# A change to a kernel

A Trainium2 kernel in Tile for eight cores. Each change is traced through the code before it is run; then its result is given, and at the end why.

## The inputs

From the reference program:

~~~python
kernel_name = 'mk_sandwich_d1_jaxref_r4_9863d5'
~~~

The reference program's inputs, by name, type and shape, before any split over the cores:

~~~text
L0_attn_hidden_states: bfloat16 [2, 2048, 1024]
L0_attn_w_qkv: bfloat16 [1536, 1024]
L0_attn_b_qkv: bfloat16 [1536]
L0_attn_w_dense: bfloat16 [1024, 1024]
L0_attn_b_dense: bfloat16 [1024]
L0_ffn_W_base: bfloat16 [1024, 1024]
L0_ffn_b_base: bfloat16 [1024]
L0_ffn_W_router: bfloat16 [8, 1024]
L0_ffn_A: bfloat16 [8, 16, 1024]
L0_ffn_B: bfloat16 [8, 1024, 16]
~~~

## The kernel

This version passes the check below. Parts that the changes do not touch are left out, as marked.

~~~python
import functools
import itertools
import numpy as np
import ml_dtypes
from concourse import mybir
import concourse.bass as bass
from concourse.masks import make_identity
ACT = mybir.ActivationFunctionType
ALU = mybir.AluOpType
F32 = mybir.dt.float32
BF = mybir.dt.bfloat16
ALL8 = ("core_a", "core_b", "hbm")
EPS = 1e-5
SM_SCALE = 1.0 / 32.0
PACE = 0.54
AHEAD = 8
WARM = 0.35
SAFE_LO, SAFE_HI = 1e-25, 1e25
def input_shard_spec():
    return {
        "L0_attn_hidden_states": ("core_a", None, None),
        "L0_attn_w_qkv": (None, ALL8),
        "L0_attn_w_dense": (None, ("core_a", "core_b")),
        "L0_ffn_W_base": (None, ALL8),
        "L0_ffn_W_router": (None, ALL8),
        "L0_ffn_A": (None, None, ALL8),
        "L0_ffn_B": (None, ALL8, None),
    }
def _rope_table():
    inv = (1.0 / 1000000.0 ** (np.arange(0, 32, 2, dtype=np.float32) / 32)).astype(np.float32)
    d = np.arange(128) % 32
    tab = np.zeros((4, 128, 2, 512), np.float32)
    for c in range(4):
        tok = ((4 * np.arange(8)[:, None] + c) * 64 + np.arange(64)[None, :]).reshape(-1).astype(np.float32)
        ang = (tok[None, :] * inv[d % 16][:, None]).astype(np.float32)
        tab[c, :, 0] = np.cos(ang)
        tab[c, :, 1] = np.where(d < 16, -1.0, 1.0)[:, None] * np.sin(ang)
    return tab.reshape(4, 128, 2, 4, 128).transpose(0, 1, 3, 2, 4).astype(ml_dtypes.bfloat16)
def _consts():
    t = np.zeros((128, 320), np.float32)
    for k in range(128):
        t[k, k] = 1.0
        t[k, 128 + (k ^ 16)] = 1.0
        t[k, 256 + k % 64 + 1 : 320] = -1e30
    return t.astype(ml_dtypes.bfloat16)
def _select():
    t = np.zeros((16, 8, 128), np.float32)
    for g in range(8):
        t[g, g] = 1.0
        t[8 + g, g] = 1.0
    return t.astype(ml_dtypes.bfloat16)
def kernel(tc, ins, outs):
# ... lines 53 to 59 left out
    G = [list(range(8))]
# ... lines 61 to 69 left out
    VG = nc.dram_tensor("vgather", [8, 9, 64, 264], BF)
    OB = [nc.dram_tensor("ogather%d" % t, [8, 128, 1024], BF) for t in range(2)]
    OA = [nc.dram_tensor("oagain%d" % t, [8, 128, 1024], BF) for t in range(4)]
    with (
        tc.tile_pool(name="const", bufs=1) as cst,
        tc.tile_pool(name="wts", bufs=1) as wts,
        tc.tile_pool(name="work", bufs=2) as wk,
        tc.tile_pool(name="pp", bufs=6) as ppool,
        tc.tile_pool(name="small", bufs=3) as sm,
        tc.tile_pool(name="psS", bufs=2, space=bass.MemoryType.PSUM) as psS,
        tc.tile_pool(name="psV", bufs=2, space=bass.MemoryType.PSUM) as psV,
        tc.tile_pool(name="psO", bufs=1, space=bass.MemoryType.PSUM) as psO,
    ):
        WKV = wts.tile([128, 8, 512], BF, name="WKV")
        WQ = wts.tile([128, 8, 1024], BF, name="WQ")
        WD = wts.tile([128, 8, 1024], BF, name="WD")
        WF = wts.tile([128, 8, 1288], BF, name="WF")
        KG = wts.tile([128, 72, 2, 64], BF, name="KG")
        KGv = KG[:].rearrange("p (r b) h k -> p r b (h k)", r=8)
        FL = wts.tile([128, 8, 16], BF, name="FL")
        shared = [WKV[:], WQ[:], WD[:], WF[:], KG[:], FL[:], VG[:]] + [o[:] for o in OB + OA]
        with tc.collective(replica_groups=G, shared_outs=shared, sems=22) as cc:
            sems = list(cc.sems)
            def bcast(dst, src, pattern, *acq):
                s = sems.pop(0)
                inc = cc.remote_dma_broadcast_einops(dst, src, remote_sem=s, repeat=pattern)
                cc.wait_inc(s, inc, acquire=list(acq))
            warm_in = cst.tile([1, 8], F32, name="warm_in")
            ctab = cst.tile([128, 320], BF, name="ctab")
            ident, perm, cmask = ctab[:, 0:128], ctab[:, 128:256], ctab[:, 256:320]
            w_nat = wts.tile([96, 16, 128], BF, tag="nat", name="w_nat")
# ... lines 101 to 106 left out
            xt = wts.tile([128, 4, 1024], BF, name="xt")
            xv = x_in[0].rearrange("(t jj c i) f -> c jj i t f", c=4, i=64, jj=2)
            def load_x(lo, hi):
                for jj in range(2):
                    nc.sync.dma_start(
                        out=xt[jj * 64 : jj * 64 + 64, lo:hi, :],
                        in_=xv[bass.ds(c_sp, 1), jj, :, lo:hi].rearrange("c i t f -> (c i) t f"),
                    )
            zero = cst.tile([64, 264], BF, name="zero")
# ... lines 116 to 119 left out
            brow = cst.tile([12, 128], BF, name="brow")
# ... lines 121 to 123 left out
            bv = cst.tile([1, 256], BF, name="bv")
# ... lines 125 to 128 left out
            ones1 = cst.tile([1, 128], BF, name="ones1")
            nc.gpsimd.memset(ones1[:], 1.0)
            onesb = cst.tile([128, 128], BF, name="onesb")
            nc.gpsimd.memset(onesb[:], 1.0)
            euler = cst.tile([128, 1], F32, name="euler")
            nc.gpsimd.memset(euler[:], float(np.e))
            mhalf = cst.tile([128, 1], F32, name="mhalf")
            nc.gpsimd.memset(mhalf[:], -0.5)
            iota8 = cst.tile([128, 8], F32, name="iota8")
# ... lines 138 to 140 left out
            def banks(*tags):
                turn = itertools.cycle(tags)
                def get(dt_, n):
                    tag = next(turn)
                    t_ = (psV if tag == "acc" else psO).tile([128, 512], F32, tag=tag, name="p_" + tag)
                    return t_[:].bitcast(dt_)[:, :n] if dt_ != F32 else t_[:, :n]
                get.skip = lambda: next(turn)
                return get
            bank_a, bank_b, bank_all = banks("oA"), banks("oB"), banks("oA", "oB", "acc", "acc")
            def stage(n):
                return wk.tile([128, 1288], BF, tag="stage", name="stage", bufs=3)[:, :n]
            order = tc.manual_schedule()
            order.__enter__()
            def warm(n, pool=psV, tag="acc"):
                ps = pool.tile([128, 512 if pool is psV else 1024], F32, tag=tag, name="warm")
                for _ in range(n):
                    nc.tensor.matmul(ps[:, 0:320], lhsT=ident, rhs=ctab[:], start=True, stop=True)
            ptw = [None, None]
            for e in (1, 0):
                ptw[e] = psS.tile([128, 1024], F32, tag="S", name="ptw")[:].bitcast(BF)[:, 0:1024]
# ... lines 161 to 175 left out
            rope = cst.tile([128, 4, 2, 128], BF, name="rope")
            def load_rope(lo, hi):
                nc.sync.dma_start(
                    out=rope[:, lo:hi], in_=rope_dram[bass.ds(c_sp, 1), :, lo:hi].rearrange("c p t s i -> (c p) t s i")
                )
            def behind(src_, *dsts):
                for dst in dsts:
                    nc.vector.tensor_scalar(out=dst, in0=src_, scalar1=0.0, scalar2=None, op0=ALU.mult)
# ... lines 184 to 186 left out
            biasT = cst.tile([128, 10], F32, name="biasT")
# ... lines 188 to 196 left out
            def rstd_of(mv):
                r = sm.tile([128, 1], F32, tag="rstd", name="rstd")
                ve = sm.tile([128, 1], F32, tag="ve", name="ve")
                nc.vector.tensor_scalar(out=ve[:], in0=mv[:, 1:2], scalar1=EPS, scalar2=None, op0=ALU.add)
                nc.gpsimd.tensor_tensor(out=r[:], in0=ve[:], in1=mhalf[:], op=ALU.pow)
                return r
            def stats():
                return sm.tile([128, 2, 6], F32, tag="st", name="st")
            def moments(st):
                mv = sm.tile([128, 2], F32, tag="mv", name="mv")
                nc.vector.bn_aggr(out=mv[:], in_=st[:].rearrange("p a b -> p (a b)"))
                return mv[:, 0:1], rstd_of(mv)
            def scaled(dst, src, mr):
                nc.vector.tensor_scalar(
                    out=dst, in0=src, scalar1=mr[0], scalar2=mr[1][:], op0=ALU.subtract, op1=ALU.mult
                )
            def half(n):
                return slice(n * 512, n * 512 + 512)
            def transposed(dst, src, pt, act=False):
                for n in range(2):
                    for k in range(4 * n, 4 * n + 4):
                        nc.tensor.transpose(pt[:, k * 128 : k * 128 + 128], src[:, k * 128 : k * 128 + 128], ident)
                    if act:
                        d = dst[:, 4 * n : 4 * n + 4].rearrange("p k c -> p (k c)")
                        if n == 0:
                            nc.scalar.copy(out=d, in_=pt[:, half(n)])
                        else:
                            nc.vector.tensor_copy(out=d, in_=pt[:, half(n)])
                if not act:
                    nc.vector.tensor_copy(out=dst.rearrange("p k c -> p (k c)"), in_=pt)
            class Rope:
                def __init__(self, dst3, ps, bias_cols, nblk, t, act):
                    self.dst3, self.ps, self.nblk, self.t = dst3, ps, nblk, t
                    self.qb = wk.tile([128, 512], BF, tag="qb", name="qb")[:, : 128 * nblk]
# ... lines 231 to 243 left out
                def blocks(self, a):
                    return a.rearrange("p (b t) -> p b t", b=self.nblk)
                def turn(self):
                    nblk = self.nblk
                    qs = wk.tile([128, 512], BF, tag="qs", name="qs", bufs=1)[:, : 128 * nblk]
                    nc.vector.stream_shuffle(out=qs, in_=self.qb, mask=[d ^ 16 for d in range(32)])
                    t1 = wk.tile([128, 512], BF, tag="t1", name="t1", bufs=1)[:, : 128 * nblk]
                    t2 = wk.tile([128, 512], BF, tag="t2", name="t2", bufs=1)[:, : 128 * nblk]
                    cos = rope[:, self.t, 0].unsqueeze(1).broadcast_to([128, nblk, 128])
                    sin = rope[:, self.t, 1].unsqueeze(1).broadcast_to([128, nblk, 128])
                    nc.vector.tensor_tensor(out=self.blocks(t1), in0=self.blocks(self.qb), in1=cos, op=ALU.mult)
                    nc.vector.tensor_tensor(out=self.blocks(t2), in0=self.blocks(qs), in1=sin, op=ALU.mult)
                    four = lambda a: a.rearrange("p (b j q) -> p b j q", b=nblk, j=2)
                    nc.vector.tensor_tensor(out=self.dst3, in0=four(t1), in1=four(t2), op=ALU.add)
# ... lines 258 to 269 left out
            KX = wts.tile([128, 2, 2, 64], BF, name="KX")
            VX56 = wts.tile([128, 264], BF, name="VX56")
            VX7 = wts.tile([128, 264], BF, name="VX7")
            def norm_stats(t):
                st = stats()
                for n in range(2):
                    nc.vector.bn_stats(out=st[:, n, :], in_=xt[:, t, half(n)])
                return moments(st)
            def norm_scale(t, mr):
                xn = wk.tile([128, 1024], BF, tag="xnx", name="xnx", bufs=1)
                scaled(xn[:], xt[:, t, :], mr)
                return xn
            def norm_turn(t, xn, ps, act=False):
                xT = wts.tile([128, 8, 128], BF, name="xnT%d" % t)
                transposed(xT[:], xn[:], ps(BF, 1024), act)
                xnT[t] = xT
            def piece(t, ps, act=False):
# ... lines 287 to 298 left out
                kown = wk.tile([128, 2, 2, 64], BF, tag="kown", name="kown")
# ... lines 300 to 317 left out
                vown = wk.tile([128, 8, 33], BF, tag="vown", name="vown")
# ... lines 319 to 331 left out
            def gather_k(t):
                kd = wts.tile([128, 2, 2, 4, 64], BF, name="Kd%d" % t)
                for r in range(4):
                    nc.vector.tensor_copy(out=kd[:, :, :, r, :], in_=KG[:, bass.ds(src_dv[r] + 2 * t, 2)])
                for i in range(2):
                    Kd[2 * t + i] = kd[:, i]
                if t < 2:
                    nc.vector.tensor_copy(
                        out=KX[:, :, t, :],
                        in_=KG[:, bass.ds((b4_dv + 3) * 9 + 2 + 2 * t, 1)].rearrange("p b h k -> p (b h) k"),
                    )
            def gather_v(t):
                vd = wts.tile([128, 2, 2, 264], BF, name="Vd%d" % t)
# ... lines 345 to 357 left out
            bd_b = cst.tile([128, 1024], BF, name="bd_b")
            bb_b = cst.tile([128, 1024], BF, name="bb_b")
            nat = {}
            def load_tail():
                both = wts.tile([128, 2, 1024], BF, tag="nat", name="both")
# ... lines 363 to 371 left out
                a_nat = nat["a_nat"] = wts.tile([128, 128], BF, name="a_nat")
                nc.sync.dma_start(out=a_nat[:], in_=A_in[:, :, :].rearrange("e r d -> (e r) d"))
                r_nat = nat["r_nat"] = wts.tile([8, 128], BF, name="r_nat")
                nc.sync.dma_start(out=r_nat[:], in_=W_router[:, :])
                bb_nat = nat["bb_nat"] = wts.tile([128, 8, 16], BF, name="bb_nat")
# ... lines 377 to 379 left out
            def tail_weights(ps):
# ... lines 381 to 383 left out
                for n in range(8):
                    nc.tensor.transpose(
                        pt[:, n * 128 : n * 128 + 128], wd_nat[:, n].rearrange("p k d -> p (k d)"), ident
                    )
                nc.vector.tensor_copy(out=md, in_=pt)
# ... lines 389 to 393 left out
                for n in range(8):
                    nc.tensor.transpose(pt[:, n * 128 : n * 128 + 128], wb_nat[:, n], ident)
                nc.vector.tensor_copy(out=mf[:, 0:1024], in_=pt)
                yield 0.5
                pt = ps(BF, 1024)
                nc.tensor.transpose(pt[:, 0:128], a_nat[:], ident)
                nc.tensor.transpose(pt[:, 128:136], r_nat[:], ident[0:8, 0:8])
                nc.tensor.transpose(pt[:, 136:264], bb_nat[:].rearrange("p e r -> p (e r)"), ident)
                nc.vector.tensor_copy(out=mf[:, 1024:1288], in_=pt[:, 0:264])
                yield 0.2
                bcast(WF[:], mf, "R p f -> S p R f", WF[:])
            QT = [wts.tile([128, 2, 2, 4, 64], BF, name="QT%d" % t) for t in range(4)]
            def project_half(t, h, ps, act=False):
                bank = ps(F32, 512)
                for blk in range(4):
                    c0 = (h * 4 + blk) * 128
                    for k in range(8):
                        nc.tensor.matmul(
                            bank[:, blk * 128 : blk * 128 + 128],
                            lhsT=WQ[:, k, c0 : c0 + 128],
                            rhs=xnT[t][:, k, :],
                            start=(k == 0),
                            stop=(k == 7),
                        )
                    yield 0.53
                turn = Rope(QT[t][:, :, h].rearrange("p j b q -> p b j q"), bank, biasT[:, 4 * h : 4 * h + 4], 4, t, act)
                turn.turn()
                turned.add((t, h))
            PX = [wts.tile([128, 1024], BF, name="PX%d" % u) for u in range(2)]
            REC = wts.tile([128, 16, 8], F32, name="REC")
            ctxT = {}
            def attention(slots, maxima=None):
                todo = []
                step = 0
                def flush(upto):
                    while todo and todo[0][0] <= upto:
                        todo.pop(0)[1]()
                for j in slots:
                    t, jj = j // 2, j % 2
                    if jj == 0:
                        ctxT[t] = wk.tile([128, 8, 128], BF, tag="ctxT", name="ctxT", bufs=4)
                    yield ("slot", j)
                    mrow = maxima(j) if maxima is not None else None
                    for u in range(2):
                        tiles = [(j, 0), (j, 1)] + [(i, a) for i in range(max(0, j - 3), j) for a in range(2)]
                        if j == 5 or j == 7:
                            tiles.append("x")
                        if j == 6:
                            tiles.append("x6")
                        grp = Group(j, u, len(tiles))
                        diag = None
                        for n, tl in enumerate(tiles):
                            if tl == "x6" and mrow is None:
                                part = (PX[u][64:128], VX56[64:128])
                            else:
                                part = scores(j, u, tl, mrow)
                                step += 1
                            last = n == len(tiles) - 1
                            if n == 0:
                                diag = part
                            else:
                                todo.append((step + 2, functools.partial(grp.weigh, *part)))
                            if last:
                                todo.append((step + 2, functools.partial(grp.weigh, *diag)))
                                todo.append((step + 2, grp.normalise))
                                todo.append((step + (4 if u and jj else 6), grp.transpose))
                            if mrow is not None or tl != "x6" and step % 2 == 0:
                                yield None
                                flush(step)
                                grp.pad()
                flush(step + 9)
            def scores(j, u, tl, mrow):
                t, jj = j // 2, j % 2
                q = QT[t]
                S = psS.tile([128, 1024], F32, tag="S", name="S")
                krows = slice(0, 128)
                if mrow is not None and tl == "x" and j == 5:
                    krows = slice(0, 64)
                elif tl == "x6":
                    krows = slice(64, 128)
                for h in range(2):
                    for bk in range(2):
                        r = 2 * u + bk
                        rows, low = slice(32 * r, 32 * r + 32), slice(32 * r, 32 * r + 16)
                        o = S[:, bk * 512 + h * 256 : bk * 512 + h * 256 + 256]
                        rhs = q[rows, jj, h].rearrange("p b q -> p (b q)")
                        if tl == "x" and j == 5 or tl == "x6":
                            mine = slice(64, 128) if tl == "x6" else slice(0, 64)
                            nc.tensor.matmul(o[mine], lhsT=KX[rows, h, 0, :], rhs=rhs, start=True, stop=True)
                            if mrow is None:
                                rhs6 = QT[3][rows, 0, h].rearrange("p b q -> p (b q)")
                                nc.tensor.matmul(o[64:128], lhsT=KX[rows, h, 0, :], rhs=rhs6, start=True, stop=True)
                        elif tl == "x":
                            nc.tensor.matmul(
                                o, lhsT=KX[rows, h].rearrange("p n k -> p (n k)"), rhs=rhs, start=True, stop=True
                            )
                        else:
                            i, a = tl
                            lk = Kd[i][rows, h, 2 * a : 2 * a + 2, :].rearrange("p r k -> p (r k)")
                            nc.tensor.matmul(o, lhsT=lk, rhs=rhs, start=True, stop=True)
                        if mrow is not None:
                            for p in range(2):
                                g = bk * 4 + h * 2 + p
                                nc.tensor.matmul(
                                    S[krows, g * 128 : g * 128 + 128],
# ... lines 499 to 504 left out
                if mrow is not None:
                    nc.vector.tensor_scalar(
                        out=S[krows, :], in0=S[krows, :], scalar1=2000.0, scalar2=None, op0=ALU.min
                    )
                if tl == "x" and j == 5 and mrow is None:
                    P = PX[u]
                elif tl == (j, 0):
                    P = ppool.tile([128, 1024], BF, tag="Pd", name="Pd", bufs=2)
                else:
                    P = ppool.tile([128, 1024], BF, tag="P", name="P")
                nc.scalar.activation(out=P[krows, :], in_=S[krows, :], func=ACT.Exp, scale=SM_SCALE)
                if tl == (j, 0):
                    nc.gpsimd.affine_select(
                        out=P[0:64, :],
                        in_=P[0:64, :],
                        pattern=[[0, 16], [1, 64]],
                        compare_op=ALU.is_ge,
                        fill=0.0,
                        base=0,
                        channel_multiplier=-1,
                    )
                if tl == "x" and j == 5:
                    return P[0:64], VX56[0:64]
                if tl == "x6":
# ... lines 529 to 532 left out
            class Group:
                def __init__(self, j, u, count):
                    self.j, self.u, self.count, self.n = j, u, count, 0
                    self.bank = None
                def allocate(self):
                    if self.bank is None:
                        self.bank = psV.tile([128, 512], F32, tag="acc", name="acc")
                        self.acc = self.bank[:, 0:264].rearrange("p (g d) -> p g d", g=8)
                def weigh(self, P, V):
                    self.allocate()
                    for h in range(2):
                        for bk in range(2):
                            kv = 4 * h + 2 * self.u + bk
                            for p in range(2):
                                c0 = bk * 512 + h * 256 + p * 128
                                nc.tensor.matmul(
                                    self.acc[:, h * 4 + bk * 2 + p, :],
                                    lhsT=P[:, c0 : c0 + 128],
                                    rhs=V[:, kv * 33 : kv * 33 + 33],
                                    start=(self.n == 0 and h == 0 and bk == 0 and p == 0),
                                    stop=(self.n == self.count - 1),
                                    skip_group_check=True,
                                )
                    self.n += 1
                    weighed[0] += 1
                def pad(self):
                    n = int((2 * WARM + 0.2 * (2 - weighed[0]) - spent[0]) / 0.0625)
                    spent[0], weighed[0] = 0.0, 0
                    if SEL[0] is not None:
                        return
                    self.allocate()
                    for _ in range(n):
                        nc.tensor.matmul(
                            self.bank[:, 392:512], lhsT=ident, rhs=ctab[:, 0:120], start=False, stop=True, skip_group_check=True
                        )
                def normalise(self):
                    rec = REC[:, 2 * self.j + self.u, :].unsqueeze(2)
                    nc.vector.reciprocal(out=rec, in_=self.acc[:, :, 32:33])
                    self.cn = wk.tile([128, 8, 32], BF, tag="cn", name="cn")
                    nc.vector.tensor_tensor(
                        out=self.cn[:], in0=self.acc[:, :, 0:32], in1=rec.broadcast_to([128, 8, 32]), op=ALU.mult
                    )
                def transpose(self):
                    t, jj = self.j // 2, self.j % 2
                    pt = self.bank[:, 264:392].bitcast(BF)
                    cf = self.cn[:].rearrange("p g d -> p (g d)")
                    for h in range(2):
                        nc.tensor.transpose(pt[:, h * 128 : h * 128 + 128], cf[:, h * 128 : h * 128 + 128], ident)
                    dst = ctxT[t][:].rearrange("p (h u e) t -> p u h e t", h=2, u=2)[:, self.u]
                    nc.vector.tensor_copy(
                        out=dst[:, :, :, jj * 64 : jj * 64 + 64], in_=pt.rearrange("p (h e q) -> p h e q", h=2, e=2)
                    )
                    done.add((self.j, self.u))
            done, SEL, spent, weighed = set(), [None], [0.0], [0]
            def row_maxima(j):
                t, jj = j // 2, j % 2
                out_ = []
                for u in range(2):
                    mneg = sm.tile([128, 8], F32, tag="mneg", name="mneg")
                    for bk in range(2):
                        rows = slice(32 * (2 * u + bk), 32 * (2 * u + bk) + 32)
                        one = slice(rows.start, rows.start + 1)
                        for h in range(2):
                            for p in range(2):
                                g = bk * 4 + h * 2 + p
                                lq = QT[t][rows, jj, h, 2 * p : 2 * p + 2, :].rearrange("p e q -> p (e q)")
                                S = psS.tile([128, 1024], F32, tag="S", name="S")
                                win = list(range(max(0, j - 3), j + 1))
                                for n, i in enumerate(win):
                                    o = S[:, n * 256 : n * 256 + 256]
                                    rk = Kd[i][rows, h, :, :].rearrange("p r k -> p (r k)")
                                    nc.tensor.matmul(o, lhsT=lq, rhs=rk, start=True, stop=False)
                                    nc.tensor.matmul(o, lhsT=onesb[one], rhs=VM[i][one], start=False, stop=True)
                                    if i == j:
                                        nc.tensor.matmul(
                                            o[:, 0:64], lhsT=ident, rhs=cmask, start=False, stop=True, skip_group_check=True
                                        )
                                m2 = sm.tile([128, 2], F32, tag="m2", name="m2")
                                nc.vector.tensor_reduce(
                                    out=m2[:, 0:1], in_=S[:, 0 : 256 * len(win)], axis=mybir.AxisListType.X, op=ALU.max
                                )
                                if j >= 5:
                                    n0, vm = {5: (1, VMX[:, 0:64]), 6: (1, VMX[:, 64:128]), 7: (2, VMX[:, 128:256])}[j]
                                    o = bank_a(F32, 64 * n0)
                                    rk = KX[rows, h, 0:n0, :].rearrange("p n k -> p (n k)")
                                    nc.tensor.matmul(o, lhsT=lq, rhs=rk, start=True, stop=False)
                                    nc.tensor.matmul(o, lhsT=onesb[one], rhs=vm[one], start=False, stop=True)
                                    nc.vector.tensor_reduce(out=m2[:, 1:2], in_=o, axis=mybir.AxisListType.X, op=ALU.max)
                                    nc.vector.tensor_tensor(out=m2[:, 0:1], in0=m2[:, 0:1], in1=m2[:, 1:2], op=ALU.max)
                                nc.vector.tensor_scalar(
                                    out=mneg[:, g : g + 1], in0=m2[:, 0:1], scalar1=-1.0, scalar2=None, op0=ALU.mult
                                )
                    mhl = sm.tile([128, 4, 2, 16], BF, tag="mhl", name="mhl", bufs=1)
                    nc.vector.memset(mhl[:], 0.0)
                    neg4 = mneg[:].unsqueeze(1).broadcast_to([128, 4, 8])
                    nc.vector.tensor_copy(out=mhl[:, :, 0, 0:8], in_=neg4)
                    nc.vector.tensor_tensor(out=mhl[:, :, 0, 8:16], in0=neg4, in1=mhl[:, :, 0, 0:8], op=ALU.subtract)
                    pt = bank_b(BF, 128)
                    nc.tensor.transpose(pt, mhl[:].rearrange("p r e g -> p (r e g)"), ident)
                    mT = sm.tile([128, 128], BF, tag="mT", name="mT", bufs=2)
                    nc.vector.tensor_copy(out=mT[:], in_=pt)
                    out_.append(mT)
                return out_
            def route(hp):
                lg = sm.tile([128, 136], F32, tag="lg", name="lg", bufs=2)
                nc.vector.tensor_copy(out=lg[:], in_=hp)
                mx = sm.tile([128, 8], F32, tag="mx", name="mx")
                ix = sm.tile([128, 8], mybir.dt.uint32, tag="ix", name="ix")
                nc.vector.max_with_indices(mx[:], ix[:], lg[:, 128:136])
                df = sm.tile([128, 1], F32, tag="df", name="df")
                nc.vector.tensor_tensor(out=df[:], in0=mx[:, 1:2], in1=mx[:, 0:1], op=ALU.subtract)
                ee = sm.tile([128, 1], F32, tag="ee", name="ee")
                nc.gpsimd.tensor_tensor(out=ee[:], in0=euler[:], in1=df[:], op=ALU.pow)
                ixf = sm.tile([128, 2], F32, tag="ixf", name="ixf")
                nc.vector.tensor_copy(out=ixf[:], in_=ix[:, 0:2])
                yield ("gap", 2)
                ep = sm.tile([128, 1], F32, tag="ep", name="ep")
                nc.vector.tensor_scalar(out=ep[:], in0=ee[:], scalar1=1.0, scalar2=0.5, op0=ALU.add, op1=ALU.mult)
                ww = sm.tile([128, 2], F32, tag="ww", name="ww")
                nc.vector.reciprocal(out=ww[:, 0:1], in_=ep[:])
                nc.vector.tensor_tensor(out=ww[:, 1:2], in0=ww[:, 0:1], in1=ee[:], op=ALU.mult)
                g1 = sm.tile([128, 8], F32, tag="g1", name="g1")
                g2 = sm.tile([128, 8], F32, tag="g2", name="g2")
# ... lines 656 to 661 left out
                hw = sm.tile([128, 128], BF, tag="hw", name="hw", bufs=2)
# ... lines 663 to 669 left out
            def post(t, fin, ps_):
                y = wk.tile([128, 1024], BF, tag="y", name="y")
# ... lines 672 to 682 left out
                yn = wk.tile([128, 1024], BF, tag="yn", name="yn")
                scaled(yn[:], y[:], mr)
                x1 = wk.tile([128, 1024], BF, tag="x1", name="x1")
# ... lines 686 to 692 left out
                xn = wk.tile([128, 1024], BF, tag="xn", name="xn")
                scaled(xn[:], x1[:], mr)
                yield ("gap", 1)
                xT = wk.tile([128, 8, 128], BF, tag="x1T", name="x1T")
# ... lines 697 to 705 left out
                y2 = wk.tile([128, 1024], BF, tag="y", name="y")
                st = stats()
                for n in range(2):
# ... lines 709 to 715 left out
                    if n == 0:
                        pt = ps_(BF, 128)
                        nc.tensor.transpose(pt, hw[:], ident)
                        hwT = sm.tile([128, 128], BF, tag="hwT", name="hwT", bufs=2)
# ... lines 720 to 729 left out
                yn = wk.tile([128, 1024], BF, tag="yn", name="yn")
                scaled(yn[:], y2[:], mr)
                fin.append(wk.tile([128, 1024], BF, tag="fin", name="fin", bufs=1))
                nc.vector.tensor_tensor(out=fin[0][:], in0=yn[:], in1=x1[:], op=ALU.add)
            early_dense = []
            def dense_part(u):
                for n in range(2):
                    for k in range(8):
                        if k // 2 % 2 == u:
                            nc.tensor.matmul(
                                early_dense[n], lhsT=ctxT[3][:, k, :], rhs=WD[:, k, half(n)], start=(k == 0), stop=False
                            )
                        if k % 4 == 3 - 2 * (1 - u):
                            yield 0.53
                    if u == 1:
                        nc.tensor.matmul(early_dense[n], lhsT=ones1[:], rhs=bd_b[0:1, half(n)], start=False, stop=True)
            def start_dense(ps):
                while any(th.parts for th in threads[:-1]) or not {(6, 0), (6, 1), (7, 0)} <= done:
                    yield ("gap", 1)
                early_dense.extend(ps(F32, 512) for n in range(2))
                yield from dense_part(0)
            def post_last(t, fin):
                ps_all = banks("acc", "acc")
                def shift_of(mr):
                    b = sm.tile([128, 1], F32, tag="shift", name="shift")
                    nc.vector.tensor_scalar(
                        out=b[:], in0=mr[0], scalar1=mr[1][:], scalar2=-1.0, op0=ALU.mult, op1=ALU.mult
                    )
                    return b
                st = stats()
                if not early_dense:
                    S = psS.tile([128, 1024], F32, tag="S", name="S")
                    early_dense.extend(S[:, half(n)] for n in range(2))
                    run(dense_part(0))
                D = early_dense
# ... lines 765 to 770 left out
                z = wk.tile([128, 1024], BF, tag="y", name="y")
# ... lines 772 to 781 left out
                xn = wk.tile([128, 1024], BF, tag="xn", name="xn")
                for n in range(2):
                    scaled(xn[:, half(n)], z[:, half(n)], mr)
                xT = wk.tile([128, 8, 128], BF, tag="x1T", name="x1T")
# ... lines 786 to 789 left out
                S = psS.tile([128, 1024], F32, tag="S", name="S")
# ... lines 791 to 795 left out
                x1 = wk.tile([128, 1024], BF, tag="x1", name="x1")
# ... lines 797 to 799 left out
                hwT = sm.tile([128, 128], BF, tag="hwT", name="hwT", bufs=2)
# ... lines 801 to 809 left out
                yn = wk.tile([128, 1024], BF, tag="yn", name="yn")
                f = wk.tile([128, 1024], BF, tag="xnx", name="xnx", bufs=1)
# ... lines 812 to 820 left out
            def store(t, src):
                for b in range(2):
                    ov = out[b].rearrange("(j c i) f -> j c i f", c=4, i=64)
                    for jj in range(2):
                        nc.sync.dma_start(
                            out=ov[2 * t + jj], in_=src[4 * b : 4 * b + 4, jj * 64 : jj * 64 + 64, :]
                        )
            O2 = KG[:].rearrange("p n h k -> p (n h k)")[:, 0:8192].rearrange("p (r f) -> p r f", r=8)
            def store_sbuf(t, src, cols, queues):
                for b in range(2):
                    ov = out[b].rearrange("(j c i) f -> j c i f", c=4, i=64)
                    for jj in range(2):
                        queues[jj].dma_start(
                            out=ov[2 * t + jj, :, :, cols].rearrange("c i f -> i c f"),
                            in_=src[jj * 64 : jj * 64 + 64, 4 * b : 4 * b + 4, cols],
                        )
            def finish(t, ps):
                while "weights" not in sent or not {(2 * t + jj, u) for jj in range(2) for u in range(2)} <= done:
                    yield ("gap", 1)
                fin = []
                yield from post(t, fin, ps)
                if t == 2:
                    bcast(O2, fin[0][:], "R p f -> S p R f", O2, WQ[:])
                    store_sbuf(t, O2, slice(0, 1024), (nc.sync, nc.sync))
                else:
                    dst = OB[t][:, :, :]
                    bcast(dst, fin[0][:], "R p f -> S R p f", dst, *((KG[:],) if t == 1 else ()))
                    store(t, OB[t])
            def finish_last(t):
                fin = []
                yield from post_last(t, fin)
                for n in range(2):
                    bcast(WQ[:, :, half(n)], fin[0][:, half(n)], "R p f -> S p R f", WQ[:, :, half(n)])
                for n in range(2):
                    store_sbuf(t, WQ, half(n), (nc.scalar, nc.sync))
            def drain(g):
                for _ in g:
                    pass
            class Thread:
                def __init__(self, *parts):
                    self.parts, self.sleep, self.hold = list(parts), 0, False
# ... lines 862 to 877 left out
            def gathers():
                for t in (1, 2, 3):
                    while t not in sent:
                        yield ("gap", 1)
                    gather_v(t)
                    yield ("gap", 6 if t == 1 else 8)
                    gather_k(t)
                    yield ("gap", 0)
            def run(g):
                while True:
                    try:
                        next(g)
                    except StopIteration as stop:
                        return stop.value
            def turned_norm(t, xn, ps):
                norm_turn(t, xn, ps)
                yield 0.5
# ... lines 895 to 907 left out
            def more_projections(ps):
                while 3 not in xnT:
                    yield ("gap", 1)
                for part in (
                    project_half(2, 0, ps),
                    project_half(2, 1, ps),
                    piece(3, ps),
                    project_half(3, 0, ps),
                    project_half(3, 1, ps),
                ):
                    yield from part
                    yield ("gap", 0)
            def next_part(g):
                for got in g:
                    if isinstance(got, tuple):
                        return
                    yield got
# ... lines 925 to 951 left out
            def advance_all(credit, steps=1):
                for th in threads:
                    th.sleep -= steps
                moved = True
                while moved and credit > 0.25:
                    moved = False
                    for th in threads:
                        if holder[0] not in (None, th) and th is not threads[0] or th.sleep > 0 or not th.parts:
                            continue
                        cost = th.advance()
                        if th is not threads[0]:
                            holder[0] = th if th.hold else None
                        moved = True
                        if cost is not None:
                            credit -= cost
                            spent[0] += cost
                        break
                return credit
            credit, holder = 0.0, [None]
            for got in attention(range(8)):
                if got is not None:
                    need = 3 if got[1] == 5 else got[1] // 2
                    while got[1] not in Kd or not {(need, 0), (need, 1)} <= turned:
                        advance_all(0.6)
                    continue
                alone = not any(th.parts for n, th in enumerate(threads[1:-1]) if n != 1)
                credit = advance_all(min(credit, 0.1) + (3 if alone else 2) * PACE, 2)
            def check_range():
                rr = sm.tile([128, 2], F32, tag="rr", name="rr")
                recf = REC[:].rearrange("p n g -> p (n g)")
                nc.vector.tensor_reduce(out=rr[:, 0:1], in_=recf, axis=mybir.AxisListType.X, op=ALU.min)
                nc.vector.tensor_reduce(out=rr[:, 1:2], in_=recf, axis=mybir.AxisListType.X, op=ALU.max)
                bad = sm.tile([128, 2], BF, tag="bad", name="bad")
                nc.vector.tensor_scalar(
                    out=bad[:, 0:1], in0=rr[:, 0:1], scalar1=SAFE_LO, scalar2=0.0, op0=ALU.is_ge, op1=ALU.is_equal
                )
                nc.vector.tensor_scalar(
                    out=bad[:, 1:2], in0=rr[:, 1:2], scalar1=SAFE_HI, scalar2=0.0, op0=ALU.is_le, op1=ALU.is_equal
                )
                fps = banks("acc")(F32, 2)
                nc.tensor.matmul(fps, lhsT=onesb[:], rhs=bad[:], start=True, stop=True)
                fl = sm.tile([128, 16], BF, tag="fl", name="fl")
                nc.gpsimd.memset(fl[:], 0.0)
                nc.vector.tensor_copy(out=fl[:, 0:2], in_=fps)
                bcast(FL[:], fl[:], "R p f -> S p R f", FL[:])
            def read_flag():
                fsum = sm.tile([128, 1], F32, tag="fsum", name="fsum")
                nc.vector.tensor_reduce(
                    out=fsum[:], in_=FL[:].rearrange("p r f -> p (r f)"), axis=mybir.AxisListType.X, op=ALU.add
                )
                flag = sm.tile([128, 1], mybir.dt.int32, tag="flag", name="flag")
                nc.vector.tensor_copy(out=flag[:], in_=fsum[:])
                return flag
# ... lines 1005 to 1008 left out
            next(last)
            count = 0
            for th in threads[:-1]:
                while th.parts:
                    th.advance()
                    count += 1
                    if count == AHEAD:
                        next(last)
            if count < AHEAD:
                next(last)
            run(last)
# ... lines 1020 to 1023 left out
            with tc.If(unsafe > 0):
# ... lines 1025 to 1028 left out
                VM = [(VMa, VMb)[i // 4][:, (i % 4) * 256 : (i % 4) * 256 + 256] for i in range(8)]
                VMX = VMb[:, 1024:1280]
                def keys_on_all(dst, col):
                    nc.tensor.matmul(dst, lhsT=col.broadcast_to([128, 128]), rhs=ident, start=True, stop=True)
                for i in range(8):
# ... lines 1034 to 1057 left out
~~~

## The check

Each version is built for the chip and then run in the instruction-level simulator with its race detector on. The run must end, and the outputs must be finite and agree with the reference within bounds. A version can fail by a data race, a semaphore race, a deadlock, NaN or inf, wrong values, a read of memory that it has not written, or a refusal by the build. The simulator fills memory that was never written with NaN and refuses most reads of bytes that still belong to an earlier tile. Tile gives a tile its slot at its first write; tiles of one tag take their slots in the order in which the code first writes them, while other ready work may be reordered; a deadlock over slots is found when the kernel is built. The race detector takes semaphore waits and drains, with what follows from them, as order. Queue order serves between TensorE's matmuls and transposes, except in the row-tile case below; on another engine it does not order a compute instruction's write after an earlier compute instruction's read, whatever the distance. It also counts as data races, when nothing orders them, two engines on one PSUM bank and 32-partition quadrant, reads included; two matmuls from different row tiles of one tiling mode into one bank and quadrant; and two Pool instructions in which different Q7 cores both read or both write the same 16 partitions, the cores being counted from each operand's start partition. A wait on an engine's compute instruction covers its earlier compute instructions. Most reads of SBUF or PSUM bytes last written under another tensor's name are refused, padding included.

## Change 1, to the kernel above

~~~diff
--- before.py
+++ after.py
@@ -420,7 +420,10 @@
                 turn.turn()
                 turned.add((t, h))
             PX = [wts.tile([128, 1024], BF, name="PX%d" % u) for u in range(2)]
-            REC = wts.tile([128, 16, 8], F32, name="REC")
+            GOOD = wts.tile([128, 256], BF, name="GOOD")
+            nc.gpsimd.memset(GOOD[:], 1.0)
+            zeros = cst.tile([128, 128], BF, name="zeros")
+            nc.gpsimd.memset(zeros[:], 0.0)
             ctxT = {}
             def attention(slots, maxima=None):
                 todo = []
@@ -456,7 +459,6 @@
                             if last:
                                 todo.append((step + 2, functools.partial(grp.weigh, *diag)))
                                 todo.append((step + 2, grp.normalise))
-                                todo.append((step + (4 if u and jj else 6), grp.transpose))
                             if mrow is not None or tl != "x6" and step % 2 == 0:
                                 yield None
                                 flush(step)
@@ -537,22 +539,22 @@
                 def allocate(self):
                     if self.bank is None:
                         self.bank = psV.tile([128, 512], F32, tag="acc", name="acc")
-                        self.acc = self.bank[:, 0:264].rearrange("p (g d) -> p g d", g=8)
                 def weigh(self, P, V):
                     self.allocate()
-                    for h in range(2):
-                        for bk in range(2):
+                    ones_col = V[:, 32:33].broadcast_to([V.shape[0], 32])
+                    for part, h in ((0, 0), (0, 1), (1, 0), (1, 1)):
+                        for ct in range(4):
+                            bk, p = ct // 2, ct % 2
                             kv = 4 * h + 2 * self.u + bk
-                            for p in range(2):
-                                c0 = bk * 512 + h * 256 + p * 128
-                                nc.tensor.matmul(
-                                    self.acc[:, h * 4 + bk * 2 + p, :],
-                                    lhsT=P[:, c0 : c0 + 128],
-                                    rhs=V[:, kv * 33 : kv * 33 + 33],
-                                    start=(self.n == 0 and h == 0 and bk == 0 and p == 0),
-                                    stop=(self.n == self.count - 1),
-                                    skip_group_check=True,
-                                )
+                            c0 = bk * 512 + h * 256 + p * 128
+                            nc.tensor.matmul(
+                                self.bank[32 * ct : 32 * ct + 32, part * 256 + h * 128 : part * 256 + h * 128 + 128],
+                                lhsT=ones_col if part else V[:, kv * 33 : kv * 33 + 32],
+                                rhs=P[:, c0 : c0 + 128],
+                                start=(self.n == 0 and part == 0 and h == 0),
+                                stop=(self.n == self.count - 1),
+                                skip_group_check=True,
+                            )
                     self.n += 1
                     weighed[0] += 1
                 def pad(self):
@@ -563,25 +565,25 @@
                     self.allocate()
                     for _ in range(n):
                         nc.tensor.matmul(
-                            self.bank[:, 392:512], lhsT=ident, rhs=ctab[:, 0:120], start=False, stop=True, skip_group_check=True
+                            self.bank[:, 0:120], lhsT=zeros[:], rhs=ctab[:, 0:120], start=False, stop=True, skip_group_check=True
                         )
                 def normalise(self):
-                    rec = REC[:, 2 * self.j + self.u, :].unsqueeze(2)
-                    nc.vector.reciprocal(out=rec, in_=self.acc[:, :, 32:33])
-                    self.cn = wk.tile([128, 8, 32], BF, tag="cn", name="cn")
-                    nc.vector.tensor_tensor(
-                        out=self.cn[:], in0=self.acc[:, :, 0:32], in1=rec.broadcast_to([128, 8, 32]), op=ALU.mult
-                    )
-                def transpose(self):
                     t, jj = self.j // 2, self.j % 2
-                    pt = self.bank[:, 264:392].bitcast(BF)
-                    cf = self.cn[:].rearrange("p g d -> p (g d)")
+                    rec = wk.tile([128, 256], F32, tag="rec", name="rec")
+                    nc.vector.reciprocal(out=rec[:], in_=self.bank[:, 256:512])
+                    dst = ctxT[t][:].rearrange("p (h u e) t -> p u h e t", h=2, u=2)[:, self.u]
                     for h in range(2):
-                        nc.tensor.transpose(pt[:, h * 128 : h * 128 + 128], cf[:, h * 128 : h * 128 + 128], ident)
-                    dst = ctxT[t][:].rearrange("p (h u e) t -> p u h e t", h=2, u=2)[:, self.u]
-                    nc.vector.tensor_copy(
-                        out=dst[:, :, :, jj * 64 : jj * 64 + 64], in_=pt.rearrange("p (h e q) -> p h e q", h=2, e=2)
-                    )
+                        cols = slice(h * 128, h * 128 + 128)
+                        nc.vector.tensor_tensor(
+                            out=dst[:, h, :, jj * 64 : jj * 64 + 64],
+                            in0=self.bank[:, cols].rearrange("p (e q) -> p e q", e=2),
+                            in1=rec[:, cols].rearrange("p (e q) -> p e q", e=2),
+                            op=ALU.mult,
+                        )
+                    for bound, op in ((SAFE_LO, ALU.is_ge), (SAFE_HI, ALU.is_le)):
+                        nc.vector.scalar_tensor_tensor(
+                            out=GOOD[:], in0=rec[:], scalar=bound, in1=GOOD[:], op0=op, op1=ALU.mult
+                        )
                     done.add((self.j, self.u))
             done, SEL, spent, weighed = set(), [None], [0.0], [0]
             def row_maxima(j):
@@ -977,22 +979,15 @@
                 alone = not any(th.parts for n, th in enumerate(threads[1:-1]) if n != 1)
                 credit = advance_all(min(credit, 0.1) + (3 if alone else 2) * PACE, 2)
             def check_range():
-                rr = sm.tile([128, 2], F32, tag="rr", name="rr")
-                recf = REC[:].rearrange("p n g -> p (n g)")
-                nc.vector.tensor_reduce(out=rr[:, 0:1], in_=recf, axis=mybir.AxisListType.X, op=ALU.min)
-                nc.vector.tensor_reduce(out=rr[:, 1:2], in_=recf, axis=mybir.AxisListType.X, op=ALU.max)
-                bad = sm.tile([128, 2], BF, tag="bad", name="bad")
-                nc.vector.tensor_scalar(
-                    out=bad[:, 0:1], in0=rr[:, 0:1], scalar1=SAFE_LO, scalar2=0.0, op0=ALU.is_ge, op1=ALU.is_equal
-                )
-                nc.vector.tensor_scalar(
-                    out=bad[:, 1:2], in0=rr[:, 1:2], scalar1=SAFE_HI, scalar2=0.0, op0=ALU.is_le, op1=ALU.is_equal
-                )
-                fps = banks("acc")(F32, 2)
+                rr = sm.tile([128, 1], F32, tag="rr", name="rr")
+                nc.vector.tensor_reduce(out=rr[:], in_=GOOD[:], axis=mybir.AxisListType.X, op=ALU.min)
+                bad = sm.tile([128, 1], BF, tag="bad", name="bad")
+                nc.vector.tensor_scalar(out=bad[:], in0=rr[:], scalar1=0.0, scalar2=None, op0=ALU.is_equal)
+                fps = banks("acc")(F32, 1)
                 nc.tensor.matmul(fps, lhsT=onesb[:], rhs=bad[:], start=True, stop=True)
                 fl = sm.tile([128, 16], BF, tag="fl", name="fl")
                 nc.gpsimd.memset(fl[:], 0.0)
-                nc.vector.tensor_copy(out=fl[:, 0:2], in_=fps)
+                nc.vector.tensor_copy(out=fl[:, 0:1], in_=fps)
                 bcast(FL[:], fl[:], "R p f -> S p R f", FL[:])
             def read_flag():
                 fsum = sm.tile([128, 1], F32, tag="fsum", name="fsum")
~~~

### Trace

1. The hunks, in order.
 - Hunk 1: `REC` goes. `GOOD` [128,256] BF (wts) and `zeros` [128,128] BF (cst) arrive, each with a Pool memset.
 - Hunk 2: the delayed `grp.transpose` entry leaves `todo`.
 - Hunk 3: `weigh` swaps operands. V is now stationary (M=32) and P moves (128 columns). Outputs go to `bank[32*ct : 32*ct+32, part*256 + h*128 ...]`, so all 512 columns of the acc bank are used.
 - Hunk 4: `pad` writes `bank[:, 0:120]` with `zeros`. `normalise` reads the bank into `rec` (new wk tag), writes `ctxT`, and updates `GOOD`. `transpose` and tag `cn` go.
 - Hunk 5: `check_range` reduces `GOOD`; `rr`, `bad` and `fps` become one column wide.

2. Space. Growth: `rec` is 1024 B times 2 against `cn` at 512 times 2, so +1024. `GOOD` is 512 against `REC` at 512, so 0. `zeros` is +256. Together +1280 B. The printed tiles before the change, padded to 32 B:
 - wts: 8192+16384+16384+20608+18432+256+4096+8192+512+1088+8192+8192+8448+768+8192+4096+512 = 132544.
 - wk: stage 7776, qb 2048, qs/t1/t2 3072, xnx 2048, kown 1024, vown 1088, ctxT 8192, cn 1024, five 4096 tags 20480, fin 2048, total 48800.
 - pp: 4096+12288 = 16384. cst: 8800. small: 4992.
 - Sum 211520; after the change 212800. The Trainium skill's SBUF page gives 224 KiB less 16 KiB of descriptor scratch, about 208 KiB, or 212992 B. The printed tiles fit with very little left. The tiles behind `VMa`/`VMb` are on left-out lines, so the true total is not formed; this remains a risk and is not a finding.

3. First trip of `weigh`, j=0, u=0, n=0. With part=0, h=0, ct=0..3, four matmuls write columns 0..127 of partitions 0-31, 32-63, 64-95 and 96-127, each with start=True. Could the start for ct=1 wipe ct=0's bits? The Trainium skill's PSUM page says that the zero region is the 2 KiB bank times the quadrants written, and each ct is a different quadrant. Then (0,1) writes columns 128..255, (1,0) 256..383 and (1,1) 384..511 with start=False on cleared bits, so they overwrite. The next tile, n=1, finds set bits and adds. At n = count-1 stop is true everywhere. The columns are disjoint inside each quadrant, so several accumulators under a single clear are sound.

4. Operand legality. `lhsT=V[:, kv*33 : kv*33+32]` has K=128, M=32; the rhs is P[:, c0:c0+128], bf16 with the same partitions. The output starts at partition 32ct, a legal column tile. `ones_col` is a step-0 free-dimension pattern on SBUF; only dim 0 must step whole rows. For the partial tiles, `P[0:64], VX56[0:64]` and `PX[u][64:128], VX56[64:128]` pair equal start partitions 0 and 64, both allowed row positions. Row tiles: does one bank and quadrant get two row tiles of one mode? j=5 adds one K=64 tile at row 0, j=6 one at row 64, and every other tile that `weigh` takes is K=128. These are different groups; for them to share a physical slot, the later one would have to wait for the earlier tile's DVE reads. No pair races.

5. Head mapping. c0 = bk*512 + h*256 + p*128 is P's block for (bk,h,p), with 128 columns ordered (e,q). Output row 32ct+d, ct=2bk+p, equals bk*64+p*32+d. The old transpose of `cf[:, h*128...]`, g=h*4+bk*2+p, put (bk,p,d) on partitions and (e,q) on columns. Same layout. The middle case u=1, h=1, bk=0 gives kv=4+2=6, as the old formula did.

6. Denominators. The old code took column 32 of each kv's own 33; the new one takes kv=0's column 32 for all heads. Is it the same value in every head? `vown` is [128,8,33] and the old divisor was that 33rd column per head; its fill is on left-out lines in `piece`. The layout shows one validity column repeated per head, since a row is either a key or a zero row (`zero` is 264 wide, covering all heads). Nothing printed makes it vary by head. The result is replicated on 32 partitions, which is the shape `rec` needs.

7. `pad`. Trip j=0, u=0: step 1 is odd, so no yield. Step 2 yields, flushes nothing due, and `grp.pad()` allocates the bank and may issue matmuls before the first weigh (due at step 4). start=False adds 0 to, or overwrites with 0, columns 0:120, which now overlap real accumulators. Before the first weigh this is harmless, since start=True then overwrites columns 0..127 in all four quadrants, even a stale NaN. Between weighs, ident was the danger, but `zeros` times the finite identity part `ctab[:, 0:120]` adds exactly 0. Could a pad follow its own `normalise`? That runs at the last step + 2, when `grp` is already the next group or the final `flush(step + 9)` is running. No.

8. PE order between pads and weighs: full-array K=128 tiles and K=128/K=64 column-tiled ones target the same bank. Queue order serves on TensorE except across row tiles of one mode; no two such row tiles meet in a group (step 4). `zeros` has its memset emitted well before any pad, under its own name.

9. `normalise`. The reciprocal reads PSUM columns 256:512 [128,256] into SBUF `rec`, all four quadrants written by part 1. Each tensor_tensor has one PSUM input and one SBUF input, which satisfies the one-PSUM-input rule. Shapes: dst[:, h, :, jj*64:+64] is [128,2,64], and both inputs rearrange 128 columns to (2,64). The output is bf16 in SBUF, so the 4-byte PSUM write rule does not apply. These same-engine read-after-writes need a wait; Tile generates them from the tile accesses.

10. `scalar_tensor_tensor` on `GOOD`: in0 `rec` and in1 `GOOD` both start at partition 0, so no quadrant clash arises. Output and in1 are the same bytes, element for element. Values are 0 or 1, exact in bf16; a NaN or out-of-range reciprocal turns the entry to 0 and it stays there. The Pool memset precedes it as a tracked write.

11. Slots and `done`. Acc has two slots. If group n starts after step a and lasts at least 2 steps, group n-1's `normalise` is due at a+2. Group n+1's first allocation comes at a+3 or later, in an iteration where `flush(step)` precedes `grp.pad()`. So the slot being reused already has its last reader emitted, and removing the later transpose only shortens its life. `done.add` moves into `normalise`, after the ctxT writes. `start_dense` and `finish` may begin sooner but only after those writes; `start_dense` also still waits for the other threads to empty. No cycle appears.

12. `check_range`: `GOOD` reduced by min to rr [128,1], is_equal 0 gives `bad` [128,1]; the ones matmul counts bad partitions into one column. `fl` is memset whole, column 0 is overwritten, and `read_flag` sums everything. With in-range sums the flag is 0, as before. No printed `REC` use remains.

13. Weighing. The riskiest new access is the zero pad into live accumulator columns; `lhsT=zeros[:]` makes it harmless and the first start=True closes the stale case. Next come the thin SBUF margin of step 2 and the builder's view of a 64-row by 32-column tile, on which the Trainium skill gives no prohibition. No certain fault is found; the forecast is a pass, with a build refusal over space as the main alternative.

Verdict before the run: it passes the check (chance of passing: 77 in 100).

### Result

The version read memory that it had not written, or went out of bounds.

~~~text
concourse.bass_interp.WorkerFailure: Worker process crashed during simulation: 1 (exit code 1), 2 (exit code 1), 3 (exit code 1), 4 (exit code 1), 5 (exit code 1), 6 (exit code 1), 7 (exit code 1), 8 (exit code 1)
Worker 1 raised RuntimeError: Attempt to read data for psum tensor acc_2677 (id: 114) accessed memory that's potentially conflicting with
- acc_2247 (line 541, id: 92)
(The other workers' errors are in this exception's `raised`, and on stderr.)
~~~

## Trying a fix

The message, cut after worker 1, says that `acc_2677` (id 114) is read over bytes of `acc_2247` (id 92). Line 541 is the `psV.tile` call in `Group.allocate`, so the earlier tile was another group's. `pad` can allocate and write a bank before the first `weigh`, two steps after its scores. Its matmul has `start=False`: where a written-bit is set it reads the old sum and adds. Formerly the closing PE transposes cleared the bank's bits and pads used columns 392:512, which they left clear. Change 1 removed those transposes, fills all 512 columns and pads 0:120, so the previous group's bits remain set. Step 7 overlooked this read. One repair is to make every pad before the first weigh overwrite, while later pads go on adding zero. `start=(self.n == 0)` in `pad` does both and keeps the padding.

~~~diff
--- before.py
+++ after.py
@@ -566,5 +566,5 @@
                     for _ in range(n):
                         nc.tensor.matmul(
-                            self.bank[:, 0:120], lhsT=zeros[:], rhs=ctab[:, 0:120], start=False, stop=True, skip_group_check=True
+                            self.bank[:, 0:120], lhsT=zeros[:], rhs=ctab[:, 0:120], start=(self.n == 0), stop=True, skip_group_check=True
                         )
                 def normalise(self):
~~~

Before the first weigh `self.n` is 0, so a pad clears the bits in all four quadrants and overwrites; the first weigh does so again. Once `self.n` is 1 or more, pads add zero to columns already written by this tile. No space or instruction count changes. The remaining risk is a fault in the column-tiled sums, the shared denominator or the `GOOD` flag that the early stop hid; the traced layout supports all three. Chance of passing: 85 in 100.

The patched version passed the check.

The run confirms that making the early pads overwrite clears the refusal, and that no further fault under this check lay behind it. It does not test the patched version on a chip. The patch only quiets the check: pads before the first `weigh` now overwrite and later ones still add zero, but in either version that `weigh` discards what the early pads left, so the sums come out the same. It adds no wait and gives up no part of the change. The printed lines show no other place to mend.

## Why change 1 failed

A `start=False` matmul adds wherever a PSUM written-bit is set. The simulator treats that add as a read, and the check refuses one of an earlier tile's bytes.

What protected these lines before was the closing PE transposes, with the pads on columns that they left clear. The Trainium skill's PSUM page says that a transpose of 2-byte elements clears the bank's bits.

A chip would likely be unharmed: the first `weigh` discards the early pad's result.

The trace in hindsight. Step 7 reached the exact line and wrote "Before the first weigh this is harmless, since start=True then overwrites columns 0..127 in all four quadrants, even a stale NaN." That argues about the final value. It assumed that an add whose result is discarded is not a read, though the stated check refuses a read of an earlier tile's bytes.

The printed code gave the rest. Step 3 followed the bits within one group and stopped at its last tile, without asking what state the next tile in the slot inherits. Step 1 noted that `transpose` goes, but no step asked what it had done to the bits. Step 11 saw only that the removal shortens the slot's life.

Step 13 repeated the error: it named the pad as the riskiest access and closed the stale case with the first `start=True`. The patched version puts that flag on the early pads themselves.

To carry over. When a change removes a bank's last transpose or other bit-clearing write, check whether a `start=False` matmul can be the first on the reused PSUM slot. Set bits make it a read of the previous tile, even if its result is later overwritten.
